# A change to a kernel

A Trainium2 kernel in raw Bass. Each change is traced through the code before it is run; then its result is given, and at the end why.

## The inputs

From the reference program:

~~~python
kernel_name = 'mk_adaln_d1_jaxref_r4_11f3d8'
~~~

The reference program's inputs, by name, type and shape:

~~~text
L0_attn_hidden_states: float32 [4, 1024, 512]
L0_attn_q_w: float32 [512, 512]
L0_attn_q_b: float32 [512]
L0_attn_k_w: float32 [32, 512]
L0_attn_k_b: float32 [32]
L0_attn_v_w: float32 [32, 512]
L0_attn_v_b: float32 [32]
L0_attn_o_w: float32 [512, 512]
L0_attn_o_b: float32 [512]
L0_ffn_SU_ug: float32 [512]
L0_ffn_SU_dp: float32 [2048]
L0_ffn_Wscale_ug: float32 [4096]
L0_ffn_Wscale_dp: float32 [512]
L0_ffn_W_up: float32 [2048, 512]
L0_ffn_W_gate: float32 [2048, 512]
L0_ffn_W_down: float32 [512, 2048]
L0_c: float32 [4, 512]
L0_wmod: float32 [512, 3072]
~~~

## The kernel

This version passes the check below. Parts that the changes do not touch are left out, as marked.

~~~python
import concourse.bass as bass
from concourse import mybir
from contextlib import ExitStack
F32 = mybir.dt.float32
F32R = mybir.dt.float32r
ALU = mybir.AluOpType
ACT = mybir.ActivationFunctionType
AX = mybir.AxisListType
P = 128
D = 512
KT = D // P
HEADS = 16
HD = D // HEADS
GROUPS = KT
FF = 2048
FT = FF // P
HALF = 512
SCALE = HD ** -0.5
EPS = 1e-5
BIG = 2.0 ** 100
UNITS = [
# ... lines 22 to 25 left out
NU = len(UNITS)
# ... lines 27 to 29 left out
WEIGHED = [
# ... lines 31 to 34 left out
SLOTS = [
# ... lines 36 to 38 left out
NS = len(SLOTS)
FIRST_PART = {qt: i for i, parts in enumerate(SLOTS) for qt, k0, _, _ in parts if qt >= 4 and k0 == 0}
AHEAD = 2
STAT_STEPS, ROOT_STEP = (4, 5), 6
NORM_ROWS = {(7, 1): 0, (7, 3): 1, (7, 5): 2, (7, 7): 3, (8, 1): 4, (8, 3): 5, (8, 5): 6, (8, 7): 7}
OUT_TILES = {3: {1: 0, 4: 1, 7: 2}, 4: {1: 3, 4: 4, 7: 5}, 5: {1: 6, 4: 7}}
# ... lines 45 to 50 stand in the diff
BLOCK_IN, STAT_LEFT, NORM_LEFT, TURN_LEFT, CROSS_LEFT, HAD_LEFT = 6, 5, 4, 3, 2, 1
TURN_UNITS, HAD_UNITS = (2, 4, 6, 8), (1, 2, 3, 4)
X_STEP, STATS_STEP, DEV_STEP, NORM_STEP, CROSS_STEP, HI_STEP = 1, 2, 3, 4, 8, 10
# ... lines 54 to 58 left out
def side_work(H, heads):
    b, n = divmod(H, HEADS)
    left = heads - H
# ... lines 62 to 72 stand in the diff
    if H - n + HEADS < heads:
        for u in range(NU):
            if (n, u) in ROWS:
                units[u].append(("rows", b + 1, *ROWS[n, u]))
# ... lines 77 to 81 left out
        for i, (_, at, u) in enumerate(f for f in FOLDS if f[0] == kind):
            if at == left:
                units[u].append((kind, i))
    for k in range(KT):
        if left == TURN_LEFT:
            units[TURN_UNITS[k]].append(("turn", k))
        if left == HAD_LEFT:
            units[HAD_UNITS[k]].append(("had", k))
# ... lines 90 to 98 stand in the diff
        begin, units = side_work(H, B * HEADS)
        order += begin + [key for unit in units for key in unit]
    return {key: place for place, key in enumerate(order)}
class Chain:
    def __init__(self, engine, sem):
        self.engine, self.sem, self.base, self.n = engine, sem, 0, 0
    def link(self, instruction):
        self.n += 1
        instruction.then_inc(self.sem, 1)
        self.engine.wait_ge(self.sem, self.base + self.n)
def program(nc, io, B, S):
    TT = S // P
    assert S == 2 * HALF and TT == 8 and B > 1
    x1_dram = nc.dram_tensor("x1_dram", (B, TT, P, D), F32).ap()
    gains_dram = nc.dram_tensor("gains_dram", (2, B, D), F32).ap()
    inverse_dram = nc.dram_tensor("inverse_sums_dram", (4, S), F32).ap()
    qw_dram = nc.dram_tensor("qw_split_dram", (GROUPS, P, 2, KT, P), F32).ap()
    across_dram = nc.dram_tensor("down_across_dram", (FF, 2, D), F32).ap()
    down_dram = nc.dram_tensor("down_split_dram", (FF, 2, D), F32).ap()
    dram = dict(x1=x1_dram, gains=gains_dram, inverse=inverse_dram, qw=qw_dram, across=across_dram, down=down_dram)
    ctx = ExitStack()
    with ctx:
        def sem(name):
            return ctx.enter_context(nc.semaphore(name))
        def place(stack, name, shape, dt=F32):
            return stack.enter_context(nc.sbuf_tensor(name, shape, dt))
        banks = ctx.enter_context(nc.psum_tensor("banks", [P, 8, HALF], F32))
        K = dict(
            ident=place(ctx, "ident", [P, P]), had=place(ctx, "hadamard", [P, P], F32R),
            mod=place(ctx, "mod", [P, 4, KT, B]), eps=place(ctx, "eps", [P, 1]),
            su=place(ctx, "signs", [P, KT + FT]), sug=place(ctx, "scale_upgate", [P, 2, FT]),
        )
        with ExitStack() as s:
            A = dict(
                ht=place(s, "h_t_split", [P, 2, KT, S], F32R), x=place(s, "x", [P, TT, D]),
                kvw=place(s, "kvw_split", [P, 2, KT, P], F32R), kv=place(s, "kv", [P, S]),
                qs=place(s, "q_split", [P, 2, S], F32R), qw=place(s, "qw_group", [P, 2, KT, P], F32R),
                masked_scores=place(s, "masked_scores", [P, 2, HALF]), mask=place(s, "mask_row", [P, HALF]),
                pr=place(s, "probs", [P, NU, HALF]), qst=place(s, "q_stacks", [P, 4, S], F32R), kst=place(s, "k_stack", [P, 2, S], F32R),
                vs=place(s, "v_ones", [P, 2, TT, 2 * HD]), og4=place(s, "o_group", [P, 4, S]), oraw=place(s, "o_raw", [P, 2, S]),
                ot=place(s, "o_split", [P, 2, KT, S], F32R), ow=place(s, "ow_split", [P, 2, KT, D], F32R),
                x1xr=place(s, "x1_and_residual", [P, 4, D]), ga=place(s, "gain_row", [P, D]),
                ob=place(s, "ob_split", [P, D], F32R), ones=place(s, "ones_rows", [P, P], F32R),
                kvb=place(s, "kvb", [P, 1]), qb=place(s, "qb_group", [P, 1]),
                m1=place(s, "max_all", [P, 8]), nm=place(s, "neg_max", [P, 2 * 8], F32R), mr=place(s, "neg_max_rows", [16, 2, P], F32R),
                sums=place(s, "sums", [P, 2, S // HD]), st6=place(s, "ln_stats", [P, TT, 6]), mv=place(s, "ln_mean_var", [P, TT, 2]),
                rs=place(s, "ln_rstd", [P, 3, TT]),
            )
        with ExitStack() as s:
            place(s, "under_fold", [P, 2 * KT * S])
            W = dict(fold=place(s, "fold_split", [P, 2, 2, D], F32R))
            with ExitStack() as first:
                W["raw"] = place(first, "fold_raw", [P, 2, D])
            W["again"] = place(s, "fold_again", [P, 2, 2, D], F32R)
# ... lines 153 to 158 stand in the diff
                hs=place(s, "h2_t", [P, KT, HALF]), wr=[place(s, "w_ring0", [P, 2, KT, 2, P], F32R)],
                ugr=[place(s, f"upgate_raw{n}", [P, KT, 2, P]) for n in range(UG_RING)],
            )
            F["wr"].append(place(s, "w_ring1", [P, 2, KT, 2, P], F32R))
            F["ys"] = [place(s, f"y_split{n}", [P, 2, HALF], F32R) for n in range(2)]
            F["dr"] = [place(s, f"d_ring{n}", [P, 2, D], F32R) for n in range(D_RING)]
            F["sg"], F["y"] = place(s, "silu_gate", [P, 2, HALF]), place(s, "y", [P, HALF])
            F["st6"], F["mv"], F["rs"] = A["st6"][:, 0:NT, :], A["mv"][:, 0:NT, :], A["rs"][:, 0:2, 0:NT]
            place(s, "under_h2", [P, 2 * S + 4 * TT * HD - 3 * HALF])
# ... lines 168 to 174 stand in the diff
    last = nc.vector.bn_stats(T["st6"][:, t, :], T["x"][:, t, :])
    if t == tiles - 1:
        chain.link(last)
        for n in range(tiles):
            last = nc.vector.bn_aggr(T["mv"][:, n, :], T["st6"][:, n, :])
        last.then_inc(T["stats_ready"], 1)
def layer_norm_deviations(nc, act, T, eps, b):
    act.wait_ge(T["stats_ready"], b + 1)
    nc.scalar.activation(T["rs"][:, 0, :], T["mv"][:, :, 1], ACT.Sqrt, bias=eps[:]).then_inc(T["sd_ready"], 1)
def layer_norm_inverses(nc, dve, chain, T, b):
    rs = T["rs"]
    dve.wait_ge(T["sd_ready"], b + 1)
# ... lines 187 to 205 stand in the diff
    STEPS = BLOCKS * FT
    x1_dram, gains_dram, inverse_dram, qw_dram = dram["x1"], dram["gains"], dram["inverse"], dram["qw"]
# ... lines 208 to 214 stand in the diff
    ht, pr, qw, qb, qs, qst, kv, m1, nm, mr = (A[n] for n in ("ht", "pr", "qw", "qb", "qs", "qst", "kv", "m1", "nm", "mr"))
    oraw, sums, og4, ot, x1xr, masked_scores = (A[n] for n in ("oraw", "sums", "og4", "ot", "x1xr", "masked_scores"))
    x, x_in, xn_ready = T["x"], T["x_in"], T["xn_ready"]
    og, on = og4[:, 0:3, :], og4[:, 3, :]
    x1, xr = x1xr[:, 0:2, :], x1xr[:, 2:4, :]
    raw, fold, again, across = W["raw"], W["fold"], W["again"], W["across"]
    fx1, xn, hs, hb, fht = F["x1"], F["xn"], F["hs"], F["hb"], F["ht"]
    ugr, wr, dr, sg, y, ys, gbw, out_sb = (F[n] for n in ("ugr", "wr", "dr", "sg", "y", "ys", "gbw", "out_sb"))
# ... lines 223 to 246 stand in the diff
    ht_lo, kst_ready = sem("ht_lo"), sem("kst_ready")
    qw_in, q_hi = sem("qw_in"), sem("q_hi")
    q_loaded = [sem(f"q_loaded{n}") for n in range(4)]
    m_loaded = [sem(f"m_loaded{n}") for n in range(4)]
    side_full, side_free = ([sem(f"{name}{n}") for n in range(SLOTS_SIDE)] for name in ("side_full", "side_free"))
    nm_ready, scored, exped, masked = sem("nm_ready"), sem("scored"), sem("exped"), sem("masked")
    sums_inverted, inverse_out, inverse_in = sem("sums_inverted"), sem("inverse_out"), sem("inverse_in")
    pv_done, o_copied = sem("pv_done"), [sem("o_copied0"), sem("o_copied1")]
    gathered, group_taken = [sem("gathered0"), sem("gathered1")], sem("group_taken")
    group_scaled, group_hi, group_normed = sem("group_scaled"), sem("group_hi"), sem("group_normed")
    dve_step = sem("dve_step")
    small_in, had_ready = sem("ffn_small_in"), sem("had_ready")
    across_in, raw_in, again_in = sem("across_in"), [sem(f"raw_in{n}") for n in range(2)], [sem(f"again_in{n}") for n in range(2)]
    fold_hi, fold_out = sem("fold_hi"), [sem(f"fold_out{n}") for n in range(2)]
    fx1_in, stats2_ready, sd2_ready, xn2_ready = sem("x1_in"), sem("stats2_ready"), sem("sd2_ready"), sem("xn2_ready")
    turned, h2_ready, crossed, hb_hi, hb_lo = sem("turned"), sem("h2_ready"), sem("crossed"), sem("hb_hi"), sem("hb_lo")
    had_done, ht2_hi, ht2_lo = sem("had_done"), sem("ht2_hi"), sem("ht2_lo")
    ug_in, d_in = [sem(f"ug_in{n}") for n in range(UG_RING)], [sem(f"d_in{n}") for n in range(D_RING)]
    ug_cast, ug_ready, ug_done, silu_ready = sem("ug_cast"), sem("ug_ready"), sem("ug_done"), sem("silu_ready")
    y_mul, y_ready, d_done, acc_done, acc_read = sem("y_mul"), sem("y_ready"), sem("d_done"), sem("acc_done"), sem("acc_read")
    projected, tail_read, gbw_in, out_ready, stored = sem("projected"), sem("tail_read"), sem("gbw_in"), sem("out_ready"), sem("stored")
    places = side_places(B)
    def side_drained(engine, r):
        engine.wait_ge(side_free[r], len([place for place in places.values() if place % SLOTS_SIDE == r]))
# ... lines 271 to 274 left out
    def side_taken(engine, key):
        r, use = slot(key)
        engine.wait_ge(side_free[r], use)
    def side_filled(engine, key):
        r, use = slot(key)
        engine.wait_ge(side_full[r], use)
        return r
    with nc.Block() as block:
        @block.sync
        def _(sp):
            def fetch_group(G):
                sp.dma_start(qw[:].bitcast(F32), qw_dram[G % GROUPS]).then_inc(qw_in, 16)
                sp.dma_start(qb[:], io["qb"][G % GROUPS]).then_inc(qw_in, 16)
            def load_stack(H):
                s = H % 4
                if H >= 4:
                    sp.wait_ge(scored, (H - 3) * NU)
                for part, of in enumerate((0, 0, 1)):
                    sp.dma_start(qst[part * HD:(part + 1) * HD, s, :].bitcast(F32), qs[s * HD:(s + 1) * HD, of, :].bitcast(F32)).then_inc(q_loaded[s], 16)
            def load_max(H):
                s = H % 4
                side_taken(sp, ("top", H))
                sp.dma_start(qst[96:98, s, :].bitcast(F32).rearrange("r (t q) -> r t q", q=P), mr[:, H % 2, :].bitcast(F32)).then_inc(m_loaded[s], 16)
# ... lines 298 to 360 left out
            def network(g):
# ... lines 362 to 373 left out
                if g == FT - 1:
                    sp.wait_ge(x1_ready, B * TT)
                    sp.dma_start(gbw[:], gains_dram[1:2].to_broadcast([P, B, D])).then_inc(gbw_in, 16)
            def step(H):
# ... lines 378 to 381 left out
                if H + 3 < ALL:
                    load_stack(H + 3)
                if H + 1 < ALL:
                    load_max(H + 1)
                if begin and begin[0][1] + 1 < ALL // 4:
# ... lines 387 to 392 stand in the diff
                    load_residual(b - 1, 1)
                tiles = OUT_TILES.get(n, {}) if b else {}
                for u, t in tiles.items():
# ... lines 396 to 411 left out
                    load_upgate(0)
                if left == CROSS_LEFT:
                    for i in range(NS - SLOTS_SIDE, NS):
# ... lines 415 to 458 stand in the diff
            sp.wait_ge(pv_done, ALL * THIRD)
            load_down(0)
# ... lines 461 to 473 left out
            sp.wait_ge(qw_in, 32 * B * GROUPS - 16)
            sp.wait_ge(kvb_in, 64)
        @block.scalar
        def _(act):
            def modulate(key):
# ... lines 479 to 482 left out
                if i >= 2:
                    act.wait_ge(ht_lo, b * 2 * KT + i - 1)
# ... lines 485 to 582 left out
            def side_step(keys):
                for key in keys:
                    if key[0] == "rows":
                        modulate(key)
                    elif key[0] in ("across", "along"):
                        fold_halves(key)
                    elif key[0] == "turn":
                        r = side_filled(act, key)
                        turn(0, key[1], side[:, r, :]).then_inc(side_free[r], 1)
                    elif key[0] == "had":
                        if key[1] == 0:
                            for n in range(2):
                                act.wait_ge(fold_out[n], 16 * FT)
                        r = side_filled(act, key)
                        round_had(0, key[1], side[:, r, :])
                    elif key[0] == "kv":
                        keys_values(key)
                    elif key[0] == "v":
                        values(key)
                    elif key[0] == "q":
                        queries(key)
                    elif key[0] == "top":
                        max_rows(key)
# ... lines 606 to 610 left out
            def round_group(G, half):
                act.wait_ge(group_scaled, 2 * G + half + 1)
                at = slice(half * HALF, (half + 1) * HALF)
                nc.scalar.activation(ot[:, 0, G % GROUPS, at], on[:, at], ACT.Copy).then_inc(group_hi, 1)
            def step(H):
                b, n = divmod(H, HEADS)
                begin, units = side_work(H, ALL)
                side_step(begin)
                for u in range(NU):
                    at = H * NU + u
                    act.wait_ge(scored, at + 1)
                    if H:
                        act.wait_ge(pv_done, (H - 1) * THIRD + (2 if u == 2 else u // THIRD + 1))
                    nc.scalar.activation(pr[:, u, :], score_bank[:, at % SLOTS_SCORE, :], ACT.Exp, scale=SCALE).then_inc(exped, 1)
# ... lines 625 to 639 left out
                        deviations(0)
                    if left == CROSS_LEFT and u >= NU - KT:
# ... lines 642 to 654 stand in the diff
            for g in range(STEPS):
                network(g)
        @block.gpsimd
        def _(pool):
            nc.gpsimd.memset(ident[:], 0.0).then_inc(const_step, 1)
            nc.gpsimd.memset(mask[:], 0.0).then_inc(const_step, 1)
            nc.gpsimd.memset(ob[:].bitcast(F32), 0.0).then_inc(const_step, 1)
            nc.gpsimd.memset(vs[:, :, :, HD:2 * HD], 1.0).then_inc(const_step, 1)
# ... lines 663 to 667 left out
            for H in range(ALL):
                for u in TRIANGLES:
                    pool.wait_ge(exped, H * NU + u + 1)
# ... lines 671 to 676 left out
        def _(dve):
            chain = Chain(dve, dve_step)
            def reduce_slot(key):
# ... lines 680 to 685 left out
                for qt, k0, w, col in SLOTS[i]:
                    out, part = m1[:, qt:qt + 1], side[:, r, col:col + w]
                    if k0 + w == (qt + 1) * P:
                        if k0:
                            side_taken(dve, ("max", H, FIRST_PART[qt]))
                        last = nc.vector.tensor_tensor_reduce(out=masked_scores[:, i % 2, col:col + w], in0=part, in1=mask[:, HALF - w:HALF],
                                                              scale=1.0, scalar=out if k0 else -BIG, op0=ALU.add, op1=ALU.max, accum_out=out)
# ... lines 693 to 874 left out
            def side_step(keys):
                for key in keys:
                    if key[0] == "rows":
                        split_rows(key)
                    elif key[0] == "kv" and key[2] == 1:
                        stack_keys(key[1])
                    elif key[0] == "q":
                        split_queries(key)
                    elif key[0] == "out":
# ... lines 884 to 889 stand in the diff
                        reduce_slot(key)
                        if key[2] == NS - 1:
                            negate_maxima(key[1])
            def step(H):
                b, n = divmod(H, HEADS)
                begin, units = side_work(H, ALL)
# ... lines 896 to 901 stand in the diff
                        add_halves(H // 4 - 1, u // 3)
                    if H > 4 and H % 4 == 1 and u in (5, 7):
# ... lines 904 to 922 left out
                    if (left, u) == (HAD_LEFT, 7):
                        split_upgate(0)
# ... lines 925 to 936 stand in the diff
                nc.vector.memset(kst[96:98, :, :].bitcast(F32), 1.0)
                chain.link(nc.vector.memset(ones[:].bitcast(F32), 0.0))
                for row in (0, 2 * HD):
# ... lines 940 to 983 stand in the diff
                network(g)
            outputs(BLOCKS - 1)
        @block.tensor
        def _(pe):
            def side_slot(key):
                r, use = slot(key)
                if use > 1:
                    pe.wait_ge(side_free[r], use - 1)
                return r
            def product(out, weights, moving, kts, last=True):
                for k in range(kts):
                    for a, m in ((0, 0), (0, 1), (1, 0)):
                        ins = nc.tensor.matmul(out, weights(a, k), moving(m, k), start=(k == 0 and a + m == 0),
                                               stop=(last and k == kts - 1 and a == 1))
# ... lines 998 to 1004 stand in the diff
                last.then_inc(side_full[r], 1)
            def keys_values(key):
                _, b, h = key
                pe.wait_ge(ht_lo, (b + 1) * 2 * KT)
                if b == 0:
                    pe.wait_ge(kvw_ready, 1)
                r = side_slot(key)
                product(side[:, r, :], lambda p, k: kvw[:, p, k, :],
                        lambda p, k: ht[:, p, k, h * HALF:(h + 1) * HALF], KT).then_inc(side_full[r], 1)
            def values(key):
# ... lines 1015 to 1018 left out
                for t in range(TT):
                    last = nc.tensor.transpose(side[:, r, t * HD:(t + 1) * HD], kv[96:P, t * P:(t + 1) * P], ident[96:P, 96:P])
                last.then_inc(side_full[r], 1)
            def queries(key):
                _, G, h = key
# ... lines 1024 to 1029 stand in the diff
            def max_slot(key):
                _, H, i = key
                b, s = H // HEADS, H % 4
# ... lines 1033 to 1040 left out
                last.then_inc(side_full[r], 1)
            def max_top(key):
                pe.wait_ge(nm_ready, key[1] + 1)
                r = side_slot(key)
                nc.tensor.transpose(side[0:16, r, 0:P], nm[:].bitcast(F32), ident[:]).then_inc(side_full[r], 1)
            def project(b, t, bank):
                if t == 0:
                    pe.wait_ge(group_normed, (b + 1) * GROUPS)
                product(bank, lambda p, k: ot[:, p, k, t * P:(t + 1) * P], lambda p, k: ow[:, p, k, :], KT, last=False)
                return nc.tensor.matmul(bank, ones[:], ob[:], start=False, stop=True)
            def output(key):
                _, b, t = key
                r = side_slot(key)
                project(b, t, side[:, r, :]).then_inc(side_full[r], 1)
# ... lines 1055 to 1132 left out
            def side_step(keys):
                for key in keys:
                    if key[0] == "rows":
                        rows(key)
                    elif key[0] == "kv":
                        keys_values(key)
                    elif key[0] == "v":
                        values(key)
                    elif key[0] == "q":
                        queries(key)
                    elif key[0] == "max":
                        max_slot(key)
                    elif key[0] == "top":
# ... lines 1146 to 1151 stand in the diff
                    elif key[0] == "had":
                        pe.wait_ge(hb_lo, key[1] + 1)
                        r = side_slot(key)
                        had_tile(0, key[1], side[:, r, :]).then_inc(side_full[r], 1)
                    else:
                        output(key)
# ... lines 1158 to 1163 stand in the diff
                    pe.wait_ge(exped, at - SLOTS_SCORE + 1)
                for kt, q0, w, col in UNITS[u]:
                    last = nc.tensor.matmul(score_bank[:, at % SLOTS_SCORE, col:col + w], kst[0:98, b % 2, kt * P:(kt + 1) * P],
                                            qst[0:98, s, q0:q0 + w], start=True, stop=True)
                last.then_inc(scored, 1)
            def weigh(H, third):
                c, parts = WEIGHED[third]
                b = H // HEADS
                if third == 0:
                    pe.wait_ge(masked, H * len(TRIANGLES) + 3)
                    if H % HEADS == 0:
                        side_taken(pe, ("v", b))
                elif third == 1:
                    pe.wait_ge(exped, H * NU + 2 * THIRD)
                else:
# ... lines 1179 to 1184 stand in the diff
                    last = nc.tensor.matmul(obank[half * 2 * HD:(half + 1) * 2 * HD, c, q0 - c * HALF:q0 - c * HALF + w],
# ... lines 1186 to 1214 stand in the diff
                for u in range(NU):
                    score(H, u)
                    side_step(units[u])
# ... lines 1218 to 1230 left out
def kernel(**inputs):
# ... lines 1232 to 1236 left out
    B, S, _ = x.shape
# ... lines 1238 to 1241 left out
    arrays = dict(
        x=lay(x.reshape(B, S // P, P, D)),
        cT=lay(a["c"].T.reshape(KT, P, B).transpose(1, 0, 2)),
        wmod=lay(a["wmod"]),
        qwT=lay(a["attn_q_w"].T), kwT=lay(a["attn_k_w"].T), vwT=lay(a["attn_v_w"].T), owT=lay(a["attn_o_w"].T),
        qb=lay(a["attn_q_b"].reshape(GROUPS, P, 1)), kb=lay(a["attn_k_b"].reshape(HD, 1)), vb=lay(a["attn_v_b"].reshape(HD, 1)),
        ob=lay(a["attn_o_b"].reshape(1, D)),
# ... lines 1249 to 1252 left out
        had=hadamard(P), across=lay(np.kron(hadamard(FT), np.eye(P // FT, dtype=np.float32))),
    )
    nc = bacc.Bacc("TRN2", target_bir_lowering=False, num_devices=1)
    io = {k: nc.dram_tensor(f"in_{k}", v.shape, mybir.dt.from_np(v.dtype), kind="ExternalInput").ap() for k, v in arrays.items()}
# ... lines 1257 to 1260 left out
~~~

## The check

Each version is built for the chip and then run in the instruction-level simulator with its race detector on. The run must end, and the outputs must be finite and agree with the reference within bounds. A version can fail by a data race, a semaphore race, a deadlock, NaN or inf, wrong values, a read of memory that it has not written, or a refusal by the build. The simulator fills memory that was never written with NaN and refuses most reads of bytes that still belong to an earlier tile. The race detector takes semaphore waits and drains, with what follows from them, as order. Queue order serves between TensorE's matmuls and transposes, except in the row-tile case below; on another engine it does not order a compute instruction's write after an earlier compute instruction's read, whatever the distance. It also counts as data races, when nothing orders them, two engines on one PSUM bank and 32-partition quadrant, reads included; two matmuls from different row tiles of one tiling mode into one bank and quadrant; and two Pool instructions in which different Q7 cores both read or both write the same 16 partitions, the cores being counted from each operand's start partition. A wait on an engine's compute instruction covers its earlier compute instructions. Most reads of SBUF or PSUM bytes last written under another tensor's name are refused, padding included.

## Change 1, to the kernel above

~~~diff
--- before.py
+++ after.py
@@ -45,6 +45,14 @@
 ROWS = {(9, 3): (0, 0), (9, 6): (0, 1), (10, 1): (0, 2), (10, 4): (0, 3), (10, 7): (1, 0), (11, 1): (1, 1), (11, 4): (1, 2), (11, 7): (1, 3)}
 KV_STEP = 12
 TOP_UNIT, INVERT_UNIT = 1, 6
+PARTS = (0, 1, 2, 5, 3, 4)
+PART_BANK = {0: 0, 1: 1, 2: 2, 5: 0, 3: 6, 4: 7}
+BESIDE_ROWS = {("rows", 0, 0, k): (2, k) for k in range(KT)}
+BESIDE_MAXIMA = {("max", 0, 2 * k + 1): (3, k) for k in range(KT)}
+FIRST_TOP_UNIT = 6
+SHIFTS_STEP, SHIFTS_UNIT = 1, 4
+FLOOR_STEPS, FLOORS = (2, 3), 5
+PROJECTION_STEP = 7
 FOLDS = [("across", left, u) for left in (19, 18, 17, 16) for u in (3, 5, 7)] + [("across", left, u) for left in (15, 14) for u in (4, 7)]
 FOLDS += [("along", left, u) for left in (10, 9, 8) for u in (3, 5, 7)] + [("along", 7, 7)]
 FOLDS += [("along", left, u) for left in (6, 5) for u in (3, 5, 7)]
@@ -62,11 +70,17 @@
     begin, units = [], [[] for _ in range(NU)]
     if n % 4 == 1 and H + 3 < heads:
         begin = [("q", (H + 3) // 4, h) for h in range(2)]
-    if H + 1 < heads:
+    if 0 < H < heads - 1:
         units[TOP_UNIT].append(("top", H + 1))
-    if H + AHEAD < heads:
+    if 0 < H < heads - AHEAD:
         for i in range(NS):
             units[i].append(("max", H + AHEAD, i))
+    if H == 0:
+        for place, key in enumerate([("max", 1, i) for i in range(NS)] + [("max", 2, i) for i in range(NS)]):
+            units[place // 2].append(key)
+        units[FIRST_TOP_UNIT].append(("top", 1))
+    if H == SHIFTS_STEP:
+        units[SHIFTS_UNIT].append(("shifts",))
     if b:
         for u, t in OUT_TILES.get(n, {}).items():
             units[u].append(("out", b - 1, t))
@@ -90,9 +104,9 @@
     return begin, units
 def side_before():
     order = [("rows", 0, h, k) for h in range(2) for k in range(KT)]
-    order += [("kv", 0, 0), ("q", 0, 0), ("kv", 0, 1), ("q", 0, 1)]
-    order += [("max", 0, i) for i in range(len(SLOTS))] + [("top", 0), ("v", 0)]
-    return order + [("max", 1, i) for i in range(len(SLOTS))]
+    order.insert(2 * KT - 1, ("q", 0, 0))
+    order += [("q", 0, 1), ("kv", 0, 0), ("kv", 0, 1)]
+    return order + [("max", 0, i) for i in range(NS)] + [("top", 0), ("v", 0)]
 def side_places(B):
     order = side_before()
     for H in range(B * HEADS):
@@ -153,6 +167,13 @@
             place(s, "under_across", [P, 2 * KT * P])
             W["across"] = place(s, "across", [P, P])
         with ExitStack() as s:
+            place(s, "under_q_split", [P, 2 * KT * S + TT * D + 2 * KT * P + S + 2 * S + 2 * KT * P + 2 * HALF + HALF])
+            Z = dict(q_split=place(s, "q_weights_split", [P, 2, KT, D], F32R))
+            place(s, "under_parts", [P, NU * HALF - 2 * KT * D + 4 * S + 2 * S + 2 * TT * 2 * HD + 4 * S + 2 * S])
+            Z["wm2"], Z["ow_raw"] = place(s, "wmod2", [P, KT, D]), place(s, "ow_raw", [P, KT, D])
+            Z["wm5"], Z["gain_parts"] = place(s, "wmod5", [P, KT, D]), place(s, "gain_parts", [P, 2, D])
+            Z["gains"] = place(s, "gains", [P, 2, D])
+        with ExitStack() as s:
             F = dict(
                 x1=[place(s, "x1_in0", [P, NT, D])], xn=place(s, "x1_normed", [P, KT, HALF]),
                 hb=place(s, "h2_crossed_split", [P, 2, KT, HALF], F32R), ht=[place(s, "h2_t_split0", [P, 2, KT, HALF], F32R)],
@@ -168,7 +189,7 @@
             F["ht"].append(place(s, "h2_t_split1", [P, 2, KT, HALF], F32R))
             F["x1"].append(place(s, "x1_in1", [P, NT, D]))
             F["gbw"], F["out_sb"] = place(s, "gbw", [P, B, D]), place(s, "out_sb", [P, NT, D])
-        phase(nc, io, dram, B, S, sem, banks, K, A, W, F)
+        phase(nc, io, dram, B, S, sem, banks, K, A, W, Z, F)
 def layer_norm_statistics(nc, dve, chain, T, b, t):
     dve.wait_ge(T["x_in"][t], 16 * (b + 1))
     tiles = len(T["x_in"])
@@ -187,19 +208,11 @@
     chain.link(nc.vector.reciprocal(rs[:, 1, :], rs[:, 0, :]))
     nc.vector.scalar_tensor_tensor(out=rs[:, 2, :], in0=T["mv"][:, :, 0], scalar=-1.0, in1=rs[:, 1, :],
                                    op0=ALU.mult, op1=ALU.mult).then_inc(T["rs_ready"], 1)
-def layer_norm_rows(nc, act, T, b, t):
+def layer_norm_rows(nc, act, T, b, t, done="xn_ready"):
     act.wait_ge(T["rs_ready"], b + 1)
     nc.scalar.activation(T["x"][:, t, :], T["x"][:, t, :], ACT.Identity, bias=T["rs"][:, 2, t:t + 1],
-                         scale=T["rs"][:, 1, t:t + 1]).then_inc(T["xn_ready"], 1)
-def floored(nc, chain, out, g, tmp):
-    chain.link(nc.vector.tensor_copy(tmp[:, 0, :], g))
-    chain.link(nc.vector.tensor_scalar(tmp[:, 2, :], tmp[:, 0, :], 0.0, 2.0, ALU.is_ge, ALU.mult))
-    nc.vector.tensor_scalar(tmp[:, 2, :], tmp[:, 2, :], 1.0, None, ALU.subtract)
-    chain.link(nc.vector.scalar_tensor_tensor(out=tmp[:, 1, :], in0=tmp[:, 0, :], scalar=-1.0, in1=tmp[:, 0, :],
-                                              op0=ALU.mult, op1=ALU.max))
-    return nc.vector.scalar_tensor_tensor(out=out, in0=tmp[:, 1, :], scalar=0.25, in1=tmp[:, 2, :],
-                                   op0=ALU.max, op1=ALU.mult)
-def phase(nc, io, dram, B, S, sem, banks, K, A, W, F):
+                         scale=T["rs"][:, 1, t:t + 1]).then_inc(T[done], 1)
+def phase(nc, io, dram, B, S, sem, banks, K, A, W, Z, F):
     TT = S // P
     ALL = B * HEADS
     BLOCKS = B * S // HALF
@@ -208,7 +221,7 @@
     across_rows, down_rows = dram["across"], dram["down"]
     ident, had, mod, eps, su, sug = (K[n] for n in ("ident", "had", "mod", "eps", "su", "sug"))
     T = dict(x=A["x"], st6=A["st6"], mv=A["mv"], rs=A["rs"], x_in=[sem(f"x_in{t}") for t in range(TT)],
-             stats_ready=sem("stats_ready"), sd_ready=sem("sd_ready"), rs_ready=sem("rs_ready"), xn_ready=sem("xn_ready"))
+             stats_ready=sem("stats_ready"), sd_ready=sem("sd_ready"), rs_ready=sem("rs_ready"), xn_ready=sem("xn_ready"), first_xn=sem("first_xn"), first_last_xn=sem("first_last_xn"))
     SLOTS_SCORE, SLOTS_SIDE = 3, 3
     score_bank, side, obank = banks[:, 0:3, :], banks[:, 3:6, :], banks[:, 6:8, :]
     ow, kvw, mask, kvb, ob, ones, kst, vs, ga = (A[n] for n in ("ow", "kvw", "mask", "kvb", "ob", "ones", "kst", "vs", "ga"))
@@ -223,24 +236,22 @@
     up_bank, gate_bank, acc = banks[:, 0:2, :], banks[:, 2:4, :], banks[:, 4:8, :]
     def lent(buffer, first, k, n):
         return buffer[:, first:first + k * n].rearrange("p (k n) -> p k n", k=k)
-    ot_flat, pr_flat = ot[:].rearrange("p a k s -> p (a k s)"), pr[:].rearrange("p u n -> p (u n)")
     og_flat = og4[:].rearrange("p a s -> p (a s)")
-    q_raw, o_raw = x1xr[:], oraw[:].rearrange("p a (k n) -> p (a k) n", k=2)
-    q_split = lent(ot_flat, 0, 2 * KT, D).rearrange("p (a k) n -> p a k n", a=2)
+    q_raw, q_split, ow_raw = x1xr[:], Z["q_split"], Z["ow_raw"]
     kv_raw = lent(masked_scores[:].rearrange("p a n -> p (a n)"), 0, KT, P)
-    wm = {0: lent(og_flat, 0, KT, D), 1: lent(og_flat, KT * D, KT, D), 2: lent(pr_flat, 0, KT, D), 5: lent(pr_flat, KT * D, KT, D),
+    wm = {0: lent(og_flat, 0, KT, D), 1: lent(og_flat, KT * D, KT, D), 2: Z["wm2"][:], 5: Z["wm5"][:],
           3: lent(og_flat, 0, KT, D), 4: lent(og_flat, KT * D, KT, D)}
-    gains_tmp = pr[0:B, 0:6, :].rearrange("b (f g) n -> b f (g n)", f=3)
-    gains = pr[0:B, 6:8, :]
-    ob_raw = ga[0:2 * HD + 1, :]
+    parts = {m: oraw[0:B, 0, n % 2 * D:(n % 2 + 1) * D] for n, m in ((0, 0), (1, 1), (0, 3), (1, 4))}
+    parts.update({2: Z["gain_parts"][0:B, 0, :], 5: Z["gain_parts"][0:B, 1, :]})
+    gains, signs, sizes, wsd = Z["gains"][0:B], x1xr[0:B, 0, :], x1xr[0:B, 1, :], x1xr[0:B, 2, :]
+    ob_raw, had_raw = ga[0:2 * HD + 1, :], oraw[:, 1, 0:P]
     ct, cs = lent(sums[:, 0, :], 0, KT, B), lent(sums[:, 1, :], 0, KT, B)
-    had_raw, wsd = masked_scores[:, 1, 0:P], pr[0:B, 8, :]
-    mod_banks, gain_banks = banks[:, 7, 0:4 * KT * B].rearrange("p (m k b) -> p m k b", m=4, k=KT), banks[0:B, 0:2, :]
-    MOD_PLACE = {0: 0, 1: 1, 3: 2, 4: 3}
+    shift_banks = banks[:, 7, 0:2 * KT * B].rearrange("p (m k b) -> p m k b", m=2, k=KT)
     c_in, wm_in = sem("c_in"), {m: sem(f"wmod_in{m}") for m in range(6)}
     kvw_in, qw_raw_in, ow_in, kvb_in, ob_in = sem("kvw_in"), sem("qw_raw_in"), sem("ow_in"), sem("kvb_in"), sem("ob_in")
     const_step, const_ready = sem("const_step"), sem("const_ready")
-    silu_done, mod_done, mod_ready, gains_done, gains_ready = sem("silu_c_done"), sem("mod_done"), sem("mod_ready"), sem("gains_done"), sem("gains_ready")
+    silu_done, part_done, part_copied, gains_ready = sem("silu_c_done"), sem("part_done"), sem("part_copied"), sem("gains_ready")
+    shifts_done, mod_ready, kvw_hi, q0_hi = sem("shifts_done"), sem("mod_ready"), sem("kvw_hi"), sem("q0_hi")
     gains_out, kvw_ready, q0_ready, qw_split_ready, qw_out = sem("gains_out"), sem("kvw_ready"), sem("q0_ready"), sem("qw_split_ready"), sem("qw_out")
     x1_ready, xr_in, ga_in = sem("x1_ready"), [sem("xr_in0"), sem("xr_in1")], sem("ga_in")
     x1_out = [sem(f"x1_out{n}") for n in range(2)]
@@ -387,6 +398,9 @@
                     fetch_group(begin[0][1] + 1)
                 if H:
                     gather(H - 1)
+                if H == FLOOR_STEPS[1] + 1:
+                    sp.wait_ge(gains_ready, 1)
+                    sp.dma_start(gains_dram.rearrange("g b n -> b g n"), gains).then_inc(gains_out, 16)
                 if b and n == 2:
                     load_gains(b - 1)
                     load_residual(b - 1, 0)
@@ -415,44 +429,44 @@
                         side_taken(sp, ("max", ALL - 1, i))
                     load_upgate(1)
             def begin():
-                sp.dma_start(ct[:], io["cT"]).then_inc(c_in, 16)
+                wmv = io["wmod"].rearrange("(k p) (m n) -> m p k n", p=P, n=D)
+                def load_part(m):
+                    sp.dma_start(wm[m], wmv[m]).then_inc(wm_in[m], 16)
+                sp.dma_start(ct, io["cT"]).then_inc(c_in, 16)
+                for m in (0, 1):
+                    load_part(m)
                 for t in range(TT):
                     sp.dma_start(x[:, t, :], io["x"][0, t]).then_inc(x_in[t], 16)
-                wmv = io["wmod"].rearrange("(k p) (m n) -> m p k n", p=P, n=D)
-                for m in (0, 1):
-                    sp.dma_start(wm[m], wmv[m]).then_inc(wm_in[m], 16)
+                sp.dma_start(q_raw, io["qwT"].rearrange("(k p) n -> p k n", p=P)).then_inc(qw_raw_in, 16)
                 for r in range(3):
                     sp.dma_start(kv_raw[:, :, r * HD:(r + 1) * HD], io["kwT"].rearrange("(k p) n -> p k n", p=P)).then_inc(kvw_in, 16)
                 sp.dma_start(kv_raw[:, :, 96:P], io["vwT"].rearrange("(k p) n -> p k n", p=P)).then_inc(kvw_in, 16)
-                sp.dma_start(q_raw, io["qwT"].rearrange("(k p) n -> p k n", p=P)).then_inc(qw_raw_in, 16)
+                sp.dma_start(qb[:], io["qb"][0]).then_inc(qw_in, 16)
+                load_part(2)
                 for r in range(3):
                     sp.dma_start(kvb[r * HD:(r + 1) * HD, :], io["kb"]).then_inc(kvb_in, 16)
                 sp.dma_start(kvb[96:P, :], io["vb"]).then_inc(kvb_in, 16)
-                sp.dma_start(qb[:], io["qb"][0]).then_inc(qw_in, 16)
-                for m in (2, 5):
-                    sp.dma_start(wm[m], wmv[m]).then_inc(wm_in[m], 16)
-                sp.dma_start(o_raw, io["owT"].rearrange("(k p) n -> p k n", p=P)).then_inc(ow_in, 16)
-                for row in (0, 2 * HD):
-                    sp.dma_start(ga[row:row + 1, :], io["ob"]).then_inc(ob_in, 16)
+                load_part(5)
+                sp.wait_ge(part_done, 2)
+                load_part(3)
+                for h in range(2):
+                    side_taken(sp, ("q", 0, h))
+                for H in range(3):
+                    load_stack(H)
+                load_part(4)
+                sp.wait_ge(qw_split_ready, 1)
+                for G in range(GROUPS):
+                    sp.dma_start(qw_dram[G], q_split[:, :, :, G * P:(G + 1) * P].bitcast(F32)).then_inc(qw_out, 16)
+                load_max(0)
                 for to, of in ((had_raw, io["had"]), (su[:, 0:KT], io["su_ug"]), (su[:, KT:], io["su_dp"]), (sug[:], io["ws_ug"]),
                                (wsd, io["ws_dp"].to_broadcast([B, D]))):
                     sp.dma_start(to, of).then_inc(small_in, 16)
-                sp.wait_ge(mod_done, 1)
-                for m in (3, 4):
-                    sp.dma_start(wm[m], wmv[m]).then_inc(wm_in[m], 16)
+                for row in (0, 2 * HD):
+                    sp.dma_start(ga[row:row + 1, :], io["ob"]).then_inc(ob_in, 16)
+                sp.dma_start(ow_raw[:], io["owT"].rearrange("(k p) n -> p k n", p=P)).then_inc(ow_in, 16)
+                sp.wait_ge(qw_out, 16 * GROUPS)
+                fetch_group(1)
             begin()
-            sp.wait_ge(qw_split_ready, 1)
-            for G in range(GROUPS):
-                sp.dma_start(qw_dram[G], q_split[:, :, :, G * P:(G + 1) * P].bitcast(F32)).then_inc(qw_out, 16)
-            for h in range(2):
-                side_taken(sp, ("q", 0, h))
-            for H in range(3):
-                load_stack(H)
-            sp.wait_ge(qw_out, 16 * GROUPS)
-            fetch_group(1)
-            sp.wait_ge(gains_ready, 1)
-            sp.dma_start(gains_dram.rearrange("g b n -> b g n"), gains).then_inc(gains_out, 16)
-            load_max(0)
             for H in range(ALL):
                 step(H)
             gather(ALL - 1)
@@ -642,13 +656,34 @@
                         round_crossed(0, (u - NU + KT,))
                     if (left, u) == (HAD_LEFT, 5):
                         cast_upgate(0)
+            def copy_part(m):
+                act.wait_ge(part_done, PARTS.index(m) + 1)
+                if m in (3, 4):
+                    act.wait_ge(shifts_done, 1)
+                nc.scalar.activation(parts[m], banks[0:B, PART_BANK[m], :], ACT.Copy).then_inc(part_copied, 1)
             act.wait_ge(c_in, 16)
-            nc.scalar.activation(cs[:], ct[:], ACT.Silu).then_inc(silu_done, 1)
+            nc.scalar.activation(cs, ct, ACT.Silu).then_inc(silu_done, 1)
+            copy_part(0)
             layer_norm_deviations(nc, act, T, eps, 0)
+            nc.scalar.activation(m1[:, 0:1], eps[:], ACT.Exp)
+            copy_part(1)
+            for t in (TT - 2, TT - 1):
+                layer_norm_rows(nc, act, T, 0, t, "first_last_xn")
+            act.wait_ge(kvw_in, 64)
+            nc.scalar.activation(kvw[:, 0], kv_raw, ACT.Copy).then_inc(kvw_hi, 1)
+            act.wait_ge(qw_raw_in, 16)
+            nc.scalar.activation(qw[:, 0], q_raw[:, :, 0:P], ACT.Copy).then_inc(q0_hi, 1)
             act.wait_ge(mod_ready, 1)
-            side_step(side_before())
-            act.wait_ge(gains_out, 16)
-            act.wait_ge(had_ready, 1)
+            before = side_before()
+            for key in before:
+                side_step([key])
+                if key == ("kv", 0, 0):
+                    copy_part(2)
+                if key == ("kv", 0, 1):
+                    copy_part(5)
+            for m in (3, 4):
+                copy_part(m)
+            act.wait_ge(qw_out, 16 * GROUPS)
             for H in range(ALL):
                 step(H)
             evacuate(ALL - 1, 1)
@@ -884,6 +919,8 @@
                         project_tile(key)
                     elif key[0] in ("across", "along"):
                         fold_rest(key)
+                    elif key[0] == "shifts":
+                        shifts(key)
                     elif key[0] == "had":
                         had_rest(0, key[1], side[:, slot(key)[0], :]).then_inc(side_free[slot(key)[0]], 1)
                     elif key[0] == "max":
@@ -896,6 +933,7 @@
                 side_step(begin)
                 for u in range(NU):
                     side_step(units[u])
+                    prepare(H, u)
                     if H and H % 4 == 0 and u == INVERT_UNIT:
                         invert_sums(H // 4 - 1)
                     if H > 4 and H % 4 == 1 and u in (1, 3):
@@ -925,12 +963,13 @@
             def split(hi, lo, raw):
                 chain.link(nc.vector.tensor_copy(hi, raw))
                 return nc.vector.tensor_tensor(lo, raw, hi.bitcast(F32), ALU.subtract)
-            def modulation(ms, done):
-                dve.wait_ge(mod_done, done)
-                for m in ms:
-                    at = MOD_PLACE[m]
-                    last = nc.vector.tensor_scalar(mod[:, at], mod_banks[:, at], float(at % 2), None, ALU.add)
-                last.then_inc(mod_ready, 1)
+            def shifts(key):
+                r = side_filled(dve, key)
+                for n in range(2):
+                    last = nc.vector.scalar_tensor_tensor(out=mod[:, 2 + n], in0=side[:, r, n * KT * B:(n + 1) * KT * B].rearrange("p (k b) -> p k b", k=KT),
+                                                          scalar=float(n), in1=su[:, 0:KT].unsqueeze(2).to_broadcast([P, KT, B]),
+                                                          op0=ALU.add, op1=ALU.mult)
+                last.then_inc(side_free[r], 1)
             def early():
                 nc.vector.memset(eps[:], EPS)
                 nc.vector.memset(obank[2 * HD:4 * HD, 0, 0:P], 0.0)
@@ -940,44 +979,67 @@
                     nc.vector.memset(ones[row:row + 1, :].bitcast(F32), 1.0)
                 for t in range(TT):
                     layer_norm_statistics(nc, dve, chain, T, 0, t)
-                modulation((0, 1), 1)
                 layer_norm_inverses(nc, dve, chain, T, 0)
                 dve.wait_ge(T["rs_ready"], 1)
-                for t in range(TT):
+                for t in range(TT - 2):
+                    if t == TT // 2:
+                        dve.wait_ge(shifts_done, 1)
+                        for n in range(2):
+                            last = nc.vector.tensor_scalar(mod[:, n], shift_banks[:, n], float(n), None, ALU.add)
+                        last.then_inc(mod_ready, 1)
                     nc.vector.tensor_scalar(x[:, t, :], x[:, t, :], T["mv"][:, t, 0:1], T["rs"][:, 1, t:t + 1],
-                                            ALU.subtract, ALU.mult).then_inc(xn_ready, 1)
-                dve.wait_ge(kvw_in, 64)
-                split(kvw[:, 0], kvw[:, 1], kv_raw).then_inc(kvw_ready, 1)
-                dve.wait_ge(qw_raw_in, 16)
-                split(qw[:, 0], qw[:, 1], q_raw[:, :, 0:P]).then_inc(q0_ready, 1)
-            def later():
-                dve.wait_ge(gains_done, 1)
-                chain.link(floored(nc, chain, gains.rearrange("b g n -> b (g n)"), gain_banks.rearrange("b g n -> b (g n)"), gains_tmp))
-                dve.wait_ge(small_in, 80)
-                nc.vector.tensor_tensor(gains[:, 1, :], gains[:, 1, :], wsd, ALU.mult).then_inc(gains_ready, 1)
-                dve.wait_ge(ow_in, 16)
-                split(ow[:, 0], ow[:, 1], o_raw)
-                nc.vector.tensor_scalar(su[:, KT:], su[:, KT:], float(FF) ** -0.5, None, ALU.mult)
-                chain.link(nc.vector.tensor_scalar(su[:, 0:KT], su[:, 0:KT], float(D) ** -0.5, None, ALU.mult))
-                modulation((3, 4), 2)
-                dve.wait_ge(mod_ready, 2)
-                chain.link(nc.vector.tensor_tensor(mod[:, 2:4], mod[:, 2:4], su[:, 0:KT].unsqueeze(1).unsqueeze(3).to_broadcast([P, 2, KT, B]), ALU.mult))
-                nc.vector.tensor_copy(had[:], had_raw).then_inc(had_ready, 1)
-                dve.wait_ge(had_ready, 1)
+                                            ALU.subtract, ALU.mult).then_inc(T["first_xn"], 1)
+                dve.wait_ge(kvw_hi, 1)
+                nc.vector.tensor_tensor(kvw[:, 1], kv_raw, kvw[:, 0].bitcast(F32), ALU.subtract).then_inc(kvw_ready, 1)
+                dve.wait_ge(q0_hi, 1)
+                nc.vector.tensor_tensor(qw[:, 1], q_raw[:, :, 0:P], qw[:, 0].bitcast(F32), ALU.subtract).then_inc(q0_ready, 1)
+            def floor(n, stage):
+                g, out = Z["gain_parts"][0:B, n, :], gains[:, n, :]
+                if (n, stage) == (0, 0):
+                    dve.wait_ge(part_copied, PARTS.index(5) + 1)
+                    dve.wait_ge(small_in, 80)
+                if stage == 0:
+                    chain.link(nc.vector.tensor_scalar(signs, g, 0.0, 2.0, ALU.is_ge, ALU.mult))
+                elif stage == 1:
+                    chain.link(nc.vector.tensor_scalar(signs, signs, 1.0, None, ALU.subtract))
+                elif stage == 2:
+                    chain.link(nc.vector.scalar_tensor_tensor(out=sizes, in0=g, scalar=-1.0, in1=g, op0=ALU.mult, op1=ALU.max))
+                elif stage == 3:
+                    chain.link(nc.vector.scalar_tensor_tensor(out=out, in0=sizes, scalar=0.25, in1=signs, op0=ALU.max, op1=ALU.mult))
+                elif n == 1:
+                    nc.vector.tensor_tensor(out, out, wsd, ALU.mult).then_inc(gains_ready, 1)
+            def projection_weights(k):
+                if k == 0:
+                    dve.wait_ge(ow_in, 16)
+                chain.link(nc.vector.tensor_copy(ow[:, 0, k, :], ow_raw[:, k, :]))
+                nc.vector.tensor_tensor(ow[:, 1, k, :], ow_raw[:, k, :], ow[:, 0, k, :].bitcast(F32), ALU.subtract)
+            def projection_bias():
                 dve.wait_ge(ob_in, 32)
                 dve.wait_ge(const_ready, 2)
                 nc.vector.tensor_copy(ob[0:1, :], ob_raw[0:1, :])
                 chain.link(nc.vector.tensor_copy(ob[2 * HD:2 * HD + 1, :], ob_raw[2 * HD:2 * HD + 1, :]))
                 chain.link(nc.vector.tensor_tensor(ob[2 * HD:2 * HD + 1, :], ob_raw[2 * HD:2 * HD + 1, :],
                                                    ob[2 * HD:2 * HD + 1, :].bitcast(F32), ALU.subtract))
+            def prepare(H, u):
+                if (H, u) == (0, NU - 1):
+                    dve.wait_ge(small_in, 80)
+                    nc.vector.tensor_scalar(su[:, KT:], su[:, KT:], float(FF) ** -0.5, None, ALU.mult)
+                    chain.link(nc.vector.tensor_scalar(su[:, 0:KT], su[:, 0:KT], float(D) ** -0.5, None, ALU.mult))
+                    nc.vector.tensor_copy(had[:], had_raw).then_inc(had_ready, 1)
+                if H in FLOOR_STEPS and u < FLOORS:
+                    floor(FLOOR_STEPS.index(H), u)
+                if H == PROJECTION_STEP and u % 2:
+                    projection_weights(u // 2)
+                if (H, u) == (PROJECTION_STEP, NU - 1):
+                    projection_bias()
             early()
             before = side_before()
-            to_max = before.index(("max", 0, 0))
-            side_step([key for key in before[:to_max] if key[0] == "rows"])
-            split(q_split[:, 0], q_split[:, 1], q_raw).then_inc(qw_split_ready, 1)
-            side_step([key for key in before[:to_max] if key[0] != "rows"])
-            later()
-            side_step(before[to_max:])
+            for key in before:
+                side_step([key])
+                if key == ("q", 0, 0):
+                    chain.link(nc.vector.tensor_copy(q_split[:, 0], q_raw))
+                if key == ("q", 0, 1):
+                    nc.vector.tensor_tensor(q_split[:, 1], q_raw, q_split[:, 0].bitcast(F32), ALU.subtract).then_inc(qw_split_ready, 1)
             for H in range(ALL):
                 step(H)
             for g in range(STEPS):
@@ -998,7 +1060,12 @@
                 return ins
             def rows(key):
                 _, b, h, k = key
-                pe.wait_ge(xn_ready, b * TT + (h + 1) * TT // 2)
+                if b:
+                    pe.wait_ge(xn_ready, (b - 1) * TT + (h + 1) * TT // 2)
+                else:
+                    pe.wait_ge(T["first_xn"], TT - 2 if h else TT // 2)
+                    if h:
+                        pe.wait_ge(T["first_last_xn"], 2)
                 r = side_slot(key)
                 for t in range(TT // 2):
                     last = nc.tensor.transpose(side[:, r, t * P:(t + 1) * P], x[:, h * TT // 2 + t, k * P:(k + 1) * P], ident[:])
@@ -1024,6 +1091,7 @@
                 pe.wait_ge(qw_in, 32 * G + 16)
                 if G == 0:
                     pe.wait_ge(q0_ready, 1)
+                    pe.wait_ge(ht_lo, (h + 1) * KT)
                 r = side_slot(key)
                 product(side[:, r, :], lambda p, k: qw[:, p, k, :],
                         lambda p, k: ht[:, p, k, h * HALF:(h + 1) * HALF], KT).then_inc(side_full[r], 1)
@@ -1146,6 +1214,9 @@
                         max_top(key)
                     elif key[0] in ("across", "along"):
                         fold_tile(key)
+                    elif key[0] == "shifts":
+                        r = side_slot(key)
+                        turned_parts((3, 4), side[:, r, :]).then_inc(side_full[r], 1)
                     elif key[0] == "turn":
                         r = side_slot(key)
                         turn(0, key[1], side[:, r, :]).then_inc(side_full[r], 1)
@@ -1158,6 +1229,8 @@
             def score(H, u):
                 b, s = H // HEADS, H % 4
                 at = H * NU + u
+                if at == 0:
+                    pe.wait_ge(part_copied, PARTS.index(5) + 1)
                 if u == 0:
                     pe.wait_ge(m_loaded[s], 16 * (H // 4 + 1))
                 if at >= SLOTS_SCORE:
@@ -1179,6 +1252,8 @@
                     pe.wait_ge(masked, (H + 1) * len(TRIANGLES))
                 if third < 2 and H:
                     pe.wait_ge(o_copied[c], H)
+                elif third < 2:
+                    pe.wait_ge(part_copied, PARTS.index(3) + c + 1)
                 begun = {0, 1} if third == 2 else set()
                 for i, (half, u, kt, q0, w, col) in enumerate(parts):
                     ends = third != 1 and half not in [p[0] for p in parts[i + 1:]]
@@ -1186,29 +1261,36 @@
                                             vs[:, b % 2, kt, :], pr[:, u, col:col + w], start=half not in begun, stop=ends)
                     begun.add(half)
                 last.then_inc(pv_done, 1)
-            def modulation(ms):
-                for m in ms:
+            def part_product(m, k):
+                if k == 0:
                     pe.wait_ge(wm_in[m], 16)
-                    for o in range(KT):
-                        for k in range(KT):
-                            last = nc.tensor.matmul(mod_banks[:, MOD_PLACE[m], o, :], wm[m][:, k, o * P:(o + 1) * P], cs[:, k, :],
-                                                    start=(k == 0), stop=(k == KT - 1))
-                last.then_inc(mod_done, 1)
-            def gain_rows():
-                for n, m in enumerate((2, 5)):
-                    pe.wait_ge(wm_in[m], 16)
+                    if m == 5:
+                        pe.wait_ge(part_copied, 1)
+                ins = nc.tensor.matmul(banks[0:B, PART_BANK[m], :], cs[:, k, :], wm[m][:, k, :], start=(k == 0), stop=(k == KT - 1))
+                if k == KT - 1:
+                    ins.then_inc(part_done, 1)
+            def turned_parts(ms, out):
+                for n, m in enumerate(ms):
+                    pe.wait_ge(part_copied, PARTS.index(m) + 1)
                     for k in range(KT):
-                        last = nc.tensor.matmul(gain_banks[:, n, :], cs[:, k, :], wm[m][:, k, :], start=(k == 0), stop=(k == KT - 1))
-                last.then_inc(gains_done, 1)
+                        last = nc.tensor.transpose(out[:, (n * KT + k) * B:(n * KT + k + 1) * B], parts[m][:, k * P:(k + 1) * P], ident[0:B, 0:B])
+                return last
             pe.wait_ge(silu_done, 1)
-            modulation((0, 1))
+            for m in (0, 1):
+                for k in range(KT):
+                    part_product(m, k)
             pe.wait_ge(const_ready, 2)
-            before = side_before()
-            to_max = before.index(("max", 0, 0))
-            side_step(before[:to_max])
-            gain_rows()
-            modulation((3, 4))
-            side_step(before[to_max:])
+            turned_parts((0, 1), banks[:, 7, :]).then_inc(shifts_done, 1)
+            for key in side_before():
+                side_step([key])
+                for beside_keys in (BESIDE_ROWS, BESIDE_MAXIMA):
+                    if key in beside_keys:
+                        part_product(*beside_keys[key])
+                if key == ("kv", 0, 1):
+                    for k in range(KT):
+                        part_product(5, k)
+            for k in range(KT):
+                part_product(4, k)
             for H in range(ALL):
                 begin, units = side_work(H, ALL)
                 side_step(begin)
~~~

### Trace

1. Hunks in order.
   - Constants: PARTS, PART_BANK (banks 0, 1, 2, 0, 6, 7), BESIDE tables, FIRST_TOP_UNIT, SHIFTS, FLOOR and PROJECTION steps.
   - `side_work`: step 0 takes max 1 and max 2, top 1 at unit 6; a "shifts" key at step 1, unit 4.
   - `side_before`: ("q",0,0) goes to index 7; max 1 leaves.
   - Z: q_weights_split, wmod2, ow_raw, wmod5, gain_parts, gains, overlaid on A.
   - `layer_norm_rows`: selectable semaphore; `floored` goes.
   - Views: `parts` in oraw[0:B, 0], had_raw in oraw[:, 1], signs/sizes/wsd in x1xr.
   - Semaphores: part_done, part_copied, shifts_done, kvw_hi, q0_hi, first_xn, first_last_xn.
   - SP: new load order; gains stored at step 4.
   - ACT: copy_part, two norm rows, hi halves; `act.wait_ge(gains_out, 16)` and the had_ready wait go.
   - DVE: shifts, prepare, floor, projection weights and bias.
   - PE: part_product, turned_parts, new waits in rows, queries, score and weigh.

2. Z offsets, in floats per partition. `under_q_split` = 8192+4096+1024+1024+2048+1024+1024+512 = 18944, which is where pr starts. q_split takes 4096 of pr's 4608. `under_parts` = 512+4096+2048+1024+4096+2048 = 13824, so Z continues at ot: wm2 0..2047, ow_raw 2048..4095, wm5 4096..6143, gain_parts 6144..7167, gains 7168..8191. ot is [2, KT, S], so ot[:,0,2:4] lies over ow_raw and ot[:,1,3] exactly over gains. No growth.

3. Is q_split gone before pr is written? ACT has `act.wait_ge(qw_out, 16 * GROUPS)` before step 0, and the four stores follow qw_split_ready. The first exp therefore follows all the reads.

4. Can startup deadlock? PE parts 0 and 1 need silu_done and wm_in. ACT copies them; between the copies it waits stats_ready, which DVE raises without waiting on ACT. DVE waits sd_ready, which ACT raises before copy_part(1). PE turns parts 0 and 1 after part_copied 2, then shifts_done 1 releases DVE at t = 4. ACT's last rows need only rs_ready. kvw_hi and q0_hi come from ACT before its mod_ready wait. SP waits part_done 2, then the q slots, which need q0_ready, ht_lo >= 4 (four rows keys precede) and qw_in 16 from `sp.dma_start(qb[:], ...)`. No cycle appears.

5. Part banks. Bank 0: part 5 waits part_copied 1, so part 0 has been read. Scores begin after part_copied 4, covering banks 0 to 2. Bank 6: `weigh` third 0 waits 5; bank 7 waits 6. Bank 7 held shift_banks: DVE read them before mod_ready, ACT's rows and then ht_lo lead PE past that before part 4. DVE's memset of obank partitions 64 to 127 is in other quadrants of bank 6 than part 3's partitions 0..B-1. These places are ordered.

6. Max order. Step 0 places 0..8 are max 1 (units 0 to 4, given NS = 9), 9..17 are max 2. nm is written for head 1 in unit 4 and turned at unit 6; head 2's negation follows slot place 17, which PE fills after top 1. Top 2 is at step 1, unit 1. The single nm survives this.

7. wm 3 and 4 reuse og4 after part_done 2, so parts 0 and 1 have been consumed. parts[3] and parts[4] reuse the oraw bytes of parts 0 and 1; copy_part waits shifts_done 1. That step is sound. Their own reader is `turned_parts((3, 4), ...)` at step 1, unit 4.

8. What else writes oraw[0:B, 0, :] before that reader? It is the buffer for raw outputs, two heads deep by its shape [P, 2, S]. The body of `evacuate` is left out. After ACT's loop only `evacuate(ALL - 1, 1)` follows, so the chunk-0 copy of a head must happen inside that head's own step, and chunk 1 inside the next. Head 0 with slot 0 would then write columns 0..511 (parts[3]) in step 0 and columns 512..1023 (parts[4]) in step 1. The output rows include partitions 0..B-1.

9. Is PE's reading ordered against those copies? score(1, 4) is at = 13 and waits exped 11, which covers ACT only through step 1, unit 1. exp(1, 6) waits pv_done 3, so weigh(0, 2) comes by about then; the ACT copy of chunk 1 needs just that pv_done. Nothing printed makes ACT wait for the side_full of ("shifts",): the reader's increment is taken by DVE alone. If weigh(0, 2) precedes unit 4's side step and the copy lies past unit 1 but before unit 5, the write races with the transposes of parts[4]; the chunk-0 copy in step 0 would also destroy parts[3], giving wrong mod[:, 2]. The exact unit is unseen.

10. Gains store. SP step 4: `sp.wait_ge(gains_ready, 1)`, then a DMA reads Z gains with `.then_inc(gains_out, 16)`. The only printed wait on gains_out, ACT's, is removed. Group 3 normalises in about steps 16 and 17, and its low half ot[:, 1, 3, :] covers the gains bytes in partitions 0..B-1. Does any wait order this DMA's read before the write? The Trainium skill's DMA page says completion is not FIFO per issuing engine and that the semaphore is the ordering. A wait in left-out `load_gains`, first called at step 18, may come too late for that write. The gains_dram read there must follow the store too. On the printed lines no wait on `gains_out` comes before that write.

11. Remaining places. floor: signs written at stage 0, changed at 1, sizes at 2, out at 3, each chained; wsd covered by small_in 80. gain_parts covered by part_copied 4. q_raw in x1xr: wsd lands after qw_split_ready, and ACT's q_raw read precedes q0_hi. ow_raw is read at step 7; ot[:,0,2] is written only after step 12. wm2 and wm5 are read long before group 0. had_raw in oraw slot 1 is read at step 0, unit 8, before head 1 exists. Operands sit in legal memories; activation copies from PSUM to SBUF fp32 are allowed.

12. Weighing. Two lifetimes look broken: parts 3 and 4 in oraw outlive head 0's evacuation, and the gains store has lost its completion wait while ot reuses its bytes. The first yields wrong values or a race by the unseen unit; the second is likely a race on any schedule without a hidden wait. With the race detector on, an unordered access would be reported before outputs are compared. The forecast is a data race, with wrong values next.

Verdict before the run: it fails with a data race (chance of passing: 20 in 100).

### Result

The version failed with a data race.

~~~text
RaceCondition: Single-core race (core 0)
WRITE(o_raw) without proper synchronization with prior op READ(o_raw) which is PE instruction #227, but this WRITE is only synchronized with PE instructions through #218.
Prior Instruction I-11482 :  PE Matmult wait:S[part_copied]>=6 out=[dt.float32@banks_set+2576:[[4096, 128], [1, 4]]] in=[dt.float32@ident_set:[[128, 4], [1, 4]], dt.float32@o_raw_set+512:[[2048, 4], [1, 128]]] start_tensor_calc=True stop_tensor_calc=True is_transpose=True tile_size=(32, 128) tile_position=(0, 0) 
Current Instruction I-2026 : ACT Activation wait:S[pv_done]>=3 out=[dt.float32@o_raw_set+512:[[2048, 128], [1, 512]]] in=[dt.float32@banks_set+3584:[[4096, 128], [1, 512]], 0, 1, 0] func=ActivationFunctionType.Copy  update:S[o_copied1]++1
~~~

## Trying a fix

Steps 8 and 9 found it: PE #227 reads parts[4] at o_raw+512, while ACT's pv_done 3 covers only #218. Parts 3 and 4 need storage outliving evacuation: wmod2 is spent and ot is unused then. The gains store of step 10 regains a completion wait.

~~~diff
--- before.py
+++ after.py
@@ -242,5 +242,6 @@
     wm = {0: lent(og_flat, 0, KT, D), 1: lent(og_flat, KT * D, KT, D), 2: Z["wm2"][:], 5: Z["wm5"][:],
           3: lent(og_flat, 0, KT, D), 4: lent(og_flat, KT * D, KT, D)}
-    parts = {m: oraw[0:B, 0, n % 2 * D:(n % 2 + 1) * D] for n, m in ((0, 0), (1, 1), (0, 3), (1, 4))}
+    parts = {m: oraw[0:B, 0, m * D:(m + 1) * D] for m in (0, 1)}
+    parts.update({3: Z["wm2"][0:B, 0, :], 4: Z["wm2"][0:B, 1, :]})
     parts.update({2: Z["gain_parts"][0:B, 0, :], 5: Z["gain_parts"][0:B, 1, :]})
     gains, signs, sizes, wsd = Z["gains"][0:B], x1xr[0:B, 0, :], x1xr[0:B, 1, :], x1xr[0:B, 2, :]
@@ -402,4 +403,5 @@
                     sp.wait_ge(gains_ready, 1)
                     sp.dma_start(gains_dram.rearrange("g b n -> b g n"), gains).then_inc(gains_out, 16)
+                    sp.wait_ge(gains_out, 16)
                 if b and n == 2:
                     load_gains(b - 1)
~~~

ACT copies part 3 after part_done 5, so PE has finished with wmod2, and ot reaches those bytes only at group 0, after DVE has taken the shifts. No space is added. SP's wait follows a DMA already issued, so it cannot close a cycle, and later gathers carry it to group 3. The remaining risk is a hidden fault, such as a left-out early write to ot or another lost startup order. Chance of passing: 73 in 100.

The patched version passed the check.

The pass confirms that the `o_raw` fault is gone; nothing was run on a chip. The move cures it. The SP wait adds order that no run showed to be needed, and no run tested that hunk alone. It gives up the overlap of the gains store with SP's later issues. That gathers carry the wait to group 3 is a guess at left-out lines. In `copy_part` the `shifts_done` wait is left over, since the reuse it guarded is gone.

## Why change 1 failed

The rule comes from the message and the check: a write after another engine's read needs a semaphore path from that read. Before the change parts 3 and 4 never passed through `oraw`. PE multiplied them into `mod_banks`, and DVE took them from there in `later()`, ahead of the maxima that head 0 needs.

A chip could be harmed too (not run): the Trainium skill's architecture page calls unsynced concurrent access by independent engines a real hazard.

The trace in hindsight. The forecast was right. Steps 8 and 9 decided it. Both leaned on the left-out `evacuate`, step 8 for its slot and chunk order, step 9 for its unit. The result settles chunk 1, not chunk 0: no message names parts[3].

Steps 10 and 12 named a second fault, the gains store. No message reported it, and the patched version adds its wait together with the move, so the runs do not show a race there; "a race on any schedule without a hidden wait" stays unproven, since left-out lines may already order the store. Step 4 gives the q slots too small a need: seven rows keys precede `("q", 0, 0)`, and `("q", 0, 1)`, which SP also waits for, needs ht_lo >= 8; all eight rows keys precede it, so the finding of no cycle stands. Step 6 assumed NS = 9 from left-out lines. The recounted offsets, 18944 and 13824, and exped 11 hold.

To carry over. When a reader of borrowed scratch moves from setup into the main loop, find the first loop write to those bytes, here the head 0 copy into `oraw`, and check that a path of waits, through whatever engines, orders it after the moved read. Here `pv_done` 3 was too early a count on PE; after the patch the path runs through DVE, which takes the shifts before group 0 is scaled.
